# A change to a kernel

A Trainium2 kernel in raw Bass. Each change is traced through the code before it is run; then its result is given, and at the end why.

## The inputs

From the reference program:

~~~python
kernel_name = 'mk_gnn_preln_d4_gnn_r32_900d8f'
~~~

The reference program's inputs, by name, type and shape:

~~~text
x: float32 [256, 512]
src: int32 [4352]
dst: int32 [4352]
edge_weight: float32 [4352]
L0_gnn_W: float32 [512, 512]
L0_gnn_b: float32 [512]
L0_gnn_diffusion_weights: float32 [4]
L1_gnn_Ws: float32 [8, 512, 64]
L1_gnn_Wb: float32 [8, 64]
L1_gnn_a_w: float32 [8, 128]
L1_gnn_a_b: float32 [8]
L2_gnn_W_l: float32 [512, 512]
L2_gnn_b_l: float32 [512]
L2_gnn_W_r: float32 [512, 512]
L2_gnn_gamma: float32 [512]
L2_gnn_beta: float32 [512]
L3_gnn_weight: float32 [512, 512]
~~~

## The kernel

This version passes the check below. Parts that the changes do not touch are left out, as marked.

~~~python
from contextlib import ExitStack
import concourse.bass as bass
from concourse import mybir
ALU = mybir.AluOpType
ACT = mybir.ActivationFunctionType
F32 = mybir.dt.float32
BF16 = mybir.dt.bfloat16
F32R = mybir.dt.float32r
I32 = mybir.dt.int32
P = 128
EPS = 1e-5
SLOPE = 0.2
STEEP = 4.0
NO_EDGE = -1e30
FLOOR = -1e29
TINY = 1e-30
def gnn_program(nc: bass.Bass, x, edges, edge_w, w0, ws, wl_T, wr_T, w3_T, rows, cols, out):
    N, D = x.shape
    E = edge_w.shape[0] * edge_w.shape[1]
    H, DP = 8, 64
    NT = N // P
    KT = D // P
    ET = E // P
    PAIRS = ET // 2
    CHUNKS = [(0, 1), (1, 4), (4, 9), (9, 14), (14, PAIRS)]
    HP = H // 2
    HALF = H // 2
    ZB = 4
    CGB = 0
    with ExitStack() as ctx:
        def sb(name, shape, dt=F32):
            return ctx.enter_context(nc.sbuf_tensor(name, shape, dt))
        sems = {}
        def sem(name):
            sems[name] = ctx.enter_context(nc.semaphore(name))
            return sems[name]
# ... lines 37 to 42 left out
        node_id = sb("node_id", [P, N, 2], BF16)
        src_hot = sb("src_hot", [P, PAIRS, N, 2], BF16)
        dst_hot = sb("dst_hot", [P, PAIRS, N, 2], BF16)
        src_w = [sb(f"src_w{i}", [P, PAIRS, N, 2], BF16) for i in range(3)]
        xs = [sb(f"x{i}", [P, NT, D]) for i in range(2)]
        xs = [xs[i % 2] for i in range(5)]
        hs = [sb(f"h{i}", [P, NT, D]) for i in range(2)]
        hs = [hs[i % 2] for i in range(4)]
        hT = [sb(f"hT{i}", [P, KT, N]) for i in range(2)]
        hT = [hT[i % 2] for i in range(3)]
        aggT = [sb("aggT", [P, KT, N])] * 2
        w0_s, ws_s, wl_s, wr_s, w3_s = (sb(f"w_{n}", [P, KT, D]) for n in ("l0", "l1", "l2l", "l2r", "l3"))
        rows_s = sb("rows_s", [P, rows.shape[1]])
        cols_s = sb("cols_s", [P, cols.shape[1]])
        b0_b = rows_s[:, 0:D]
# ... lines 58 to 68 left out
        prod = [sb("prod", [P, KT, D])[:, :, :], probs[:, 4:8].rearrange("p h t n -> p h (t n)")]
        prod_b = [hs[1][:, j, :] for j in range(2)]
        v_s = sb("v_s", [P, KT + 1, 2, H])
        ident_r = sb("ident_r", [16, 16], F32R)
        wx = sb("wx", [P, NT, H, DP])
        cnt = sb("cnt", [P, NT, N])
        cnt_T = sb("cnt_T", [P, NT, N])
# ... lines 76 to 92 left out
        sd = sb("sd", [P, 4, NT])
        rs = sb("rs", [P, 4, NT])
        nmr = sb("nmr", [P, 4, NT])
        hwb = aggT[0][:].rearrange("p (t j) n -> p t (j n)", t=NT)
        tu = sb("tu", [P, NT, 2, H])
        tuT = [sb(f"tuT_{part}", [16, N], F32R) for part in ("high", "low")]
        zmax = sb("zmax", [P, NT, H])
# ... lines 100 to 113 left out
        bank = [ctx.enter_context(nc.psum_tensor(f"bank{i}", [P, 512], F32)) for i in range(8)]
        def halves(b):
            return bank[b][:, :].rearrange("p (a n) -> p a n", a=2)
        MIX = 4
        BY_DVE = (3, 5, 7)
        TB = (3, 6, 7)
        for name in ("ld_edges", "ld_ew", "ld_x0", "ld_x1", "ld_w0", "ld_ws", "ld_wl", "ld_wr",
                     "ld_w3", "ld_rows", "ld_cols", "node_ids", "ident_ok", "eye_ok", "eye_w_ok", "x2_beta", "identr_ok", "prod_ok", "zero_ok",
                     "edges_ok", "ew_ok", "hot_ok", "srcw0_ok", "srcw1_ok", "srcw2_ok",
                     "counts_pe", "cnt_dve", "cnt_act", "cntT_pe", "cntT_ok", "sym_ok", "dinv_ok", "rsum_ok", "y2s_ok",
                     "poly0_ok", "prod1_pe", "poly1_ok", "prod2_pe", "poly2_ok",
                     "mask_ok", "rdeg_ok", "rdegb_pe", "cntmean_ok",
                     "h0T_pe", "h0T_act", "h0T_act2", "hw_pe", "hwb_ok", "mix_pe", "mixrelu_ok", "sum0_ok", "nmean0_ok", "sq0_ok", "rs0_ok",
                     "v_ok", "vb_ok", "h1T_pe", "h1T_act", "h1T_dve", "tu_pe", "tu_ok", "tuT_pe", "tuT_ok", "tuT_lo",
                     "ub_pe", "zmax_ok", "top_ok", "smax_ok", "shift_ok", "wx_pe", "wx_ok",
                     "relu4_ok", "t4_ok", "leaky_ok", "exp_ok", "term_ok", "termT_pe", "probs_act", "probs_dve", "att_pe", "scaled_ok", "x2_ok",
                     "h2T_pe", "h2T_act", "h2T_dve", "agg2_pe", "agg2_act", "agg2_dve", "l2_pe", "relu_ok", "bn_ok", "bnsd_ok",
                     "bnaff_ok", "y_ok", "yT_pe", "weighed_pe", "wT_ok",
                     "agg3_pe", "agg3_act", "agg3_dve", "l3_pe", "x_ok", "warm_ok", "stored", "dve_own", "act_own", "pool_own"):
            sem(name)
        for layer in range(4):
            for name in ("mv", "sd", "nmr", "h_act", "h_dve"):
                sem(f"ln{layer}_{name}")
        S = sems
        block = ctx.enter_context(nc.Block())
        @block.sync
        def _(sp):
            sp.dma_start(edges_i[:], edges).then_inc(S["ld_edges"], 16)
            sp.dma_start(ew[:], edge_w).then_inc(S["ld_ew"], 16)
            sp.dma_start(xs[0][:, 0, :], x[0:P, :]).then_inc(S["ld_x0"], 16)
            sp.dma_start(xs[0][:, 1, :], x[P:N, :]).then_inc(S["ld_x1"], 16)
            sp.dma_start(w0_s[:], w0.rearrange("(k p) n -> p k n", p=P)).then_inc(S["ld_w0"], 16)
            sp.dma_start(rows_s[:], rows.broadcast_to([P, rows.shape[1]])).then_inc(S["ld_rows"], 16)
            sp.dma_start(cols_s[:], cols).then_inc(S["ld_cols"], 16)
            for dst, src, name in ((ws_s, ws, "ld_ws"),
                                   (wr_s, wr_T, "ld_wr"), (wl_s, wl_T, "ld_wl"), (w3_s, w3_T, "ld_w3")):
                sp.dma_start(dst[:], src.rearrange("(k p) n -> p k n", p=P)).then_inc(S[name], 16)
            for t in range(NT):
                sp.wait_ge(S["x_ok"], t + 1)
                sp.dma_start(out[t * P:(t + 1) * P, :], xs[4][:, t, :]).then_inc(S["stored"], 16)
            sp.wait_ge(S["stored"], 16 * NT)
        @block.gpsimd
        def _(pool):
            nc.gpsimd.memset(eps_s[:], EPS).then_inc(S["zero_ok"], 1)
            nc.gpsimd.iota(node_id[:], pattern=[[1, N], [0, 2]], base=0, channel_multiplier=0,
                           allow_small_or_imprecise_dtypes=True).then_inc(S["node_ids"], 1)
            nc.gpsimd.memset(ident[:], 0.0).then_inc(S["pool_own"], 1)
            nc.gpsimd.memset(eye[:], 0.0).then_inc(S["pool_own"], 1)
            pool.wait_ge(S["pool_own"], 2)
            pool.wait_ge(S["ld_ew"], 16)
            nc.gpsimd.tensor_copy(ew_part[:, 0, :], ew[:]).then_inc(S["ew_ok"], 1)
            pool.wait_ge(S["ew_ok"], 1)
            nc.gpsimd.tensor_tensor(ew_rest[:, 0, :], ew[:], ew_part[:, 0, :], ALU.subtract).then_inc(S["pool_own"], 1)
            pool.wait_ge(S["pool_own"], 3)
            nc.gpsimd.tensor_copy(ew_part[:, 1, :], ew_rest[:, 0, :]).then_inc(S["ew_ok"], 1)
            pool.wait_ge(S["ew_ok"], 2)
            nc.gpsimd.tensor_tensor(ew_lo32[:], ew_rest[:, 0, :], ew_part[:, 1, :], ALU.subtract).then_inc(S["ew_ok"], 1)
            pool.wait_ge(S["ew_ok"], 3)
            nc.gpsimd.affine_select(out=ident[:], in_=ident[:], compare_op=ALU.not_equal, fill=1.0, base=0,
                                    pattern=[[-1, P]], channel_multiplier=1).then_inc(S["ident_ok"], 1)
            pool.wait_ge(S["ident_ok"], 1)
            nc.gpsimd.affine_select(out=eye[:], in_=eye[:], compare_op=ALU.not_equal, fill=1.0, base=0,
                                    pattern=[[P, NT], [-1, N]], channel_multiplier=1).then_inc(S["eye_ok"], 1)
            pool.wait_ge(S["eye_ok"], 1)
            def middle_part(c):
                a, b = CHUNKS[c]
                pool.wait_ge(S["hot_ok"], 2 * c + 2)
                nc.gpsimd.tensor_tensor(
                    src_w[1][:, a:b], src_hot[:, a:b],
                    ew_part[:, 1, 2 * a:2 * b].rearrange("p (g i) -> p g i", i=2).unsqueeze(2).broadcast_to([P, b - a, N, 2]),
                    ALU.mult).then_inc(S["srcw1_ok"], 1)
                pool.wait_ge(S["srcw1_ok"], c + 1)
            def score_products(j):
                nc.gpsimd.tensor_tensor(prod[j], ws_s[:], a_b[:, j].unsqueeze(1).broadcast_to([P, KT, D]), ALU.mult
                                        ).then_inc(S["prod_ok"], 1)
                pool.wait_ge(S["prod_ok"], 2 * j + 1)
                nc.gpsimd.tensor_tensor(prod_b[j], wb_b, a_b[:, j], ALU.mult).then_inc(S["prod_ok"], 1)
                pool.wait_ge(S["prod_ok"], 2 * j + 2)
            for c in range(3):
                middle_part(c)
            pool.wait_ge(S["ld_rows"], 16)
            pool.wait_ge(S["ld_ws"], 16)
            score_products(0)
            score_products(1)
            middle_part(3)
            middle_part(4)
            for h in range(H):
                pool.wait_ge(S["relu4_ok"], h + 1)
                nc.gpsimd.tensor_tensor(term[h % ZB], term[h % ZB], z_s[h % ZB], ALU.add).then_inc(S["leaky_ok"], 1)
                pool.wait_ge(S["leaky_ok"], h + 1)
            for t, name in enumerate(("ln2_h_act", "ln2_h_dve")):
                pool.wait_ge(S[name], 1)
                if t:
                    pool.wait_ge(S["x2_beta"], t)
                nc.gpsimd.tensor_tensor(xs[2][:, t, :], xs[2][:, t, :], beta_b, ALU.add).then_inc(S["x2_beta"], 1)
        @block.scalar
        def _(act):
            def layernorm_act(layer):
                act.wait_ge(S[f"ln{layer}_mv"], NT)
                nc.scalar.activation(sd[:, layer, :], bmv[:, layer, :, 1], ACT.Sqrt, bias=eps_s[:, 0:1]).then_inc(S[f"ln{layer}_sd"], 1)
                act.wait_ge(S[f"ln{layer}_nmr"], 1)
                nc.scalar.activation(hs[layer][:, 0, :], xs[layer][:, 0, :], ACT.Relu, bias=nmr[:, layer, 0:1],
                                     scale=rs[:, layer, 0:1]).then_inc(S[f"ln{layer}_h_act"], 1)
            def weight_low(c):
                a, b = CHUNKS[c]
                act.wait_ge(S["hot_ok"], 2 * c + 2)
                for g in range(a, b):
                    for i in range(2):
                        last = nc.scalar.activation(src_w[2][:, g, :, i], src_hot[:, g, :, i], ACT.Copy,
                                                    scale=ew_lo32[:, 2 * g + i:2 * g + i + 1])
                last.then_inc(S["srcw2_ok"], 1)
# ... lines 225 to 240 left out
            for t, name in enumerate(("ln0_h_act", "ln0_h_dve")):
                nc.scalar.activation(hs[0][:, t, :], xs[0][:, t, :], ACT.Relu, bias=nmr[:, 0, t:t + 1],
                                     scale=rs[:, 0, t:t + 1]).then_inc(S[name], 1)
            for j in range(2):
                act.wait_ge(S["h0T_pe"], j + 1)
                nc.scalar.copy(hT[0][:, 2 * j:2 * j + 2, :], halves(4 + j)).then_inc(S["h0T_act"], 1)
            weight_low(1)
            act.wait_ge(S["counts_pe"], 2)
            nc.scalar.copy(cnt[:, 1, :], bank[1][:, 0:N]).then_inc(S["cnt_act"], 1)
            act.wait_ge(S["ld_rows"], 16)
            act.wait_ge(S["eye_ok"], 1)
            for j in (2, 1):
                nc.scalar.activation(eye_w[j], eye[:], ACT.Copy, scale=dw_b[:, j:j + 1]).then_inc(S["eye_w_ok"], 1)
            weight_low(2)
            weight_low(3)
            weight_low(4)
            act.wait_ge(S["dinv_ok"], 1)
            for t in range(NT):
                act.wait_ge(S["mix_pe"], t + 1)
                nc.scalar.activation(xs[1][:, t, :], bank[MIX + t][:], ACT.Relu, scale=dinv[:, t:t + 1]).then_inc(S["mixrelu_ok"], 1)
            layernorm_act(1)
            act.wait_ge(S["h1T_pe"], 1)
            nc.scalar.copy(hT[1][:, 0:2, :], halves(4)).then_inc(S["h1T_act"], 1)
            nc.scalar.activation(warm[:], eps_s[:], ACT.Exp).then_inc(S["warm_ok"], 1)
            act.wait_ge(S["tuT_pe"], 1)
            nc.scalar.copy(tuT[0][:], bank[3][0:16, 0:N]).then_inc(S["tuT_ok"], 1)
            def steep_side(h):
                act.wait_ge(S["zmax_ok"], NT * h + NT)
# ... lines 269 to 281 left out
            def sources_first(h):
                act.wait_ge(S["termT_pe"], h + 1)
                nc.scalar.copy(probs[:, h], halves(TB[h % len(TB)])).then_inc(S["probs_act"], 1)
            act.wait_ge(S["t4_ok"], 1)
            steep_side(0)
            steep_side(1)
            for h in range(H):
# ... lines 289 to 291 left out
                if h and h - 1 not in BY_DVE:
                    sources_first(h - 1)
            nc.scalar.activation(warm[:], eps_s[:], ACT.Sqrt).then_inc(S["warm_ok"], 1)
            layernorm_act(2)
            act.wait_ge(S["h2T_pe"], 1)
            nc.scalar.copy(hT[2][:, 0:2, :], halves(4)).then_inc(S["h2T_act"], 1)
            act.wait_ge(S["agg2_pe"], 1)
            nc.scalar.copy(aggT[0][:, 0:2, :], halves(0)).then_inc(S["agg2_act"], 1)
            for m in range(KT):
                act.wait_ge(S["l2_pe"], m + 1)
                nc.scalar.activation(r_s[:, m, :], bank[4 + m][:, 0:N], ACT.Relu,
                                     bias=cols_s[:, CGB + m:CGB + m + 1]).then_inc(S["relu_ok"], 1)
                act.wait_ge(S["bn_ok"], m + 1)
                nc.scalar.activation(bn_sd[:, m:m + 1], bn2[:, m, 1:2], ACT.Sqrt, bias=eps_s[:, 0:1]).then_inc(S["bnsd_ok"], 1)
            layernorm_act(3)
            act.wait_ge(S["weighed_pe"], 1)
            nc.scalar.copy(weighted_T[:], halves(2)).then_inc(S["wT_ok"], 1)
            act.wait_ge(S["agg3_pe"], 1)
            nc.scalar.copy(aggT[1][:, 0:2, :], halves(4)).then_inc(S["agg3_act"], 1)
        @block.vector
        def _(dve):
            own = [0]
            def then(ins):
                own[0] += 1
                ins.then_inc(S["dve_own"], 1)
                dve.wait_ge(S["dve_own"], own[0])
            def layernorm_stats(layer, ready):
                for t in range(NT):
                    ready(t)
                    then(nc.vector.bn_stats(bst[:, layer, t, :], xs[layer][:, t, :]))
                    nc.vector.bn_aggr(bmv[:, layer, t, :], bst[:, layer, t, :]).then_inc(S[f"ln{layer}_mv"], 1)
            def layernorm_apply(layer):
                dve.wait_ge(S[f"ln{layer}_sd"], 1)
                then(nc.vector.reciprocal(rs[:, layer, :], sd[:, layer, :]))
                nc.vector.scalar_tensor_tensor(out=nmr[:, layer, :], in0=bmv[:, layer, :, 0], scalar=-1.0, in1=rs[:, layer, :],
                                               op0=ALU.mult, op1=ALU.mult).then_inc(S[f"ln{layer}_nmr"], 1)
                dve.wait_ge(S[f"ln{layer}_nmr"], 1)
                then(nc.vector.tensor_scalar(hs[layer][:, 1, :], xs[layer][:, 1, :], rs[:, layer, 1:2], nmr[:, layer, 1:2],
                                             ALU.mult, ALU.add))
                nc.vector.tensor_scalar(hs[layer][:, 1, :], hs[layer][:, 1, :], 0.0, None, ALU.max).then_inc(S[f"ln{layer}_h_dve"], 1)
            def one_hot(hot, which, c):
                a, b = CHUNKS[c]
                idx = edges_bf[:, which, 2 * a:2 * b].rearrange("p (g i) -> p g i", i=2)
                nc.vector.tensor_tensor(hot[:, a:b], idx.unsqueeze(2).broadcast_to([P, b - a, N, 2]),
                                        node_id[:].unsqueeze(1).broadcast_to([P, b - a, N, 2]), ALU.is_equal).then_inc(S["hot_ok"], 1)
            def weight_high(c):
                a, b = CHUNKS[c]
                dve.wait_ge(S["hot_ok"], 2 * c + 2)
                part = ew_part[:, 0, 2 * a:2 * b].rearrange("p (g i) -> p g i", i=2)
                nc.vector.tensor_tensor(src_w[0][:, a:b], src_hot[:, a:b], part.unsqueeze(2).broadcast_to([P, b - a, N, 2]),
                                        ALU.mult).then_inc(S["srcw0_ok"], 1)
            dve.wait_ge(S["ld_edges"], 16)
            then(nc.vector.tensor_copy(edges_bf[:], edges_i[:]))
            dve.wait_ge(S["node_ids"], 1)
            for c in range(len(CHUNKS)):
                one_hot(dst_hot, 1, c)
                one_hot(src_hot, 0, c)
                if c == 2:
                    dve.wait_ge(S["ln0_sd"], 1)
                    then(nc.vector.reciprocal(rs[:, 0, :], sd[:, 0, :]))
                    nc.vector.tensor_tensor(nmr[:, 0, :], nmean0[:], rs[:, 0, :], ALU.mult).then_inc(S["ln0_nmr"], 1)
            dve.wait_ge(S["ew_ok"], 1)
            weight_high(0)
            weight_high(1)
            weight_high(2)
            def score_vectors(j):
                dve.wait_ge(S["prod_ok"], 2 * j + 2)
                nc.vector.tensor_reduce(v_s[:, 0:KT, j, :], prod[j].rearrange("p k (h d) -> p k h d", d=DP),
                                        mybir.AxisListType.X, ALU.add).then_inc(S["v_ok"], 1)
                nc.vector.tensor_reduce(v_s[:, KT, j, :], prod_b[j].rearrange("p (h d) -> p h d", d=DP),
                                        mybir.AxisListType.X, ALU.add).then_inc(S["v_ok"], 1)
            dve.wait_ge(S["counts_pe"], 1)
            nc.vector.tensor_copy(cnt[:, 0, :], bank[0][:, 0:N]).then_inc(S["cnt_dve"], 1)
            dve.wait_ge(S["cntT_pe"], 1)
            dve.wait_ge(S["cnt_dve"], 1)
# ... lines 367 to 400 left out
            for t in range(NT):
                nc.vector.scalar_tensor_tensor(out=poly[2][:, t, :], in0=eye[:, t, :], scalar=rsum_w0[:, t:t + 1], in1=halves(5)[:, t, :],
                                               op0=ALU.mult, op1=ALU.add).then_inc(S["poly2_ok"], 1)
            dve.wait_ge(S["hw_pe"], 1)
            nc.vector.tensor_tensor(hwb[:, 0, :], bank[6][:], b0_b, ALU.add).then_inc(S["hwb_ok"], 1)
            dve.wait_ge(S["hw_pe"], 2)
            nc.vector.tensor_tensor(hwb[:, 1, :], bank[7][:], b0_b, ALU.add).then_inc(S["hwb_ok"], 1)
            score_vectors(1)
            dve.wait_ge(S["v_ok"], 4)
            nc.vector.tensor_tensor(v_s[:, KT, 0, :], v_s[:, KT, 0, :], ab_b, ALU.add).then_inc(S["vb_ok"], 1)
            def residual_0(t):
                dve.wait_ge(S["mixrelu_ok"], t + 1)
                then(nc.vector.tensor_tensor(xs[1][:, t, :], xs[1][:, t, :], xs[0][:, t, :], ALU.add))
            layernorm_stats(1, residual_0)
            layernorm_apply(1)
            dve.wait_ge(S["h1T_pe"], 2)
            nc.vector.tensor_copy(hT[1][:, 2:4, :], halves(5)).then_inc(S["h1T_dve"], 1)
            weight_high(3)
            weight_high(4)
            dve.wait_ge(S["tu_pe"], 1)
            dve.wait_ge(S["vb_ok"], 1)
            nc.vector.tensor_tensor(tu[:].rearrange("p t j h -> p t (j h)"), bank[3][:, 0:32].rearrange("p (t c) -> p t c", t=NT),
                                    v_s[:, KT].rearrange("p j h -> p (j h)").unsqueeze(1).broadcast_to([P, NT, 2 * H]),
                                    ALU.add).then_inc(S["tu_ok"], 1)
            dve.wait_ge(S["cntT_ok"], 2 * NT)
            nc.vector.tensor_scalar(mask[:], cnt_T[:], 0.0, NO_EDGE, ALU.is_equal, ALU.mult).then_inc(S["mask_ok"], 1)
# ... lines 427 to 436 left out
            nc.vector.tensor_tensor(tuT[1][:], bank[3][0:16, 0:N], tuT[0][:].bitcast(F32), ALU.subtract).then_inc(S["tuT_lo"], 1)
# ... lines 438 to 467 left out
            def attention_out(half):
                hh = slice(HALF * half, HALF * half + HALF)
                dve.wait_ge(S["term_ok"], NT * HALF * (half + 1))
                then(nc.vector.tensor_scalar(den[:, :, hh], den[:, :, hh], TINY, None, ALU.max))
                then(nc.vector.reciprocal(rden[:, :, hh], den[:, :, hh]))
                cols_h = slice(half * HALF * DP, (half + 1) * HALF * DP)
                for dt in range(NT):
                    dve.wait_ge(S["att_pe"], NT * half + dt + 1)
                    nc.vector.tensor_tensor(
                        xs[2][:, dt, cols_h].rearrange("p (h d) -> p h d", d=DP), bank[dt][:, cols_h].rearrange("p (h d) -> p h d", d=DP),
                        rden[:, dt, hh].unsqueeze(2).broadcast_to([P, HALF, DP]), ALU.mult).then_inc(S["scaled_ok"], 1)
                for dt in range(NT):
                    dve.wait_ge(S["scaled_ok"], NT * half + dt + 1)
                    nc.vector.tensor_tensor(xs[2][:, dt, cols_h], xs[2][:, dt, cols_h], xs[1][:, dt, cols_h], ALU.add
                                            ).then_inc(S["x2_ok"], 1)
            dve.wait_ge(S["mask_ok"], 1)
            for h in range(2):
                for dt in range(NT):
                    masked_source(h, dt)
# ... lines 487 to 491 left out
            def sources_first(h):
                dve.wait_ge(S["termT_pe"], h + 1)
                nc.vector.tensor_copy(probs[:, h], halves(TB[h % len(TB)])).then_inc(S["probs_dve"], 1)
# ... lines 495 to 509 left out
            attention_out(1)
            layernorm_stats(2, lambda t: dve.wait_ge(S["x2_ok"], NT + t + 1))
            layernorm_apply(2)
            dve.wait_ge(S["h2T_pe"], 2)
            nc.vector.tensor_copy(hT[2][:, 2:4, :], halves(5)).then_inc(S["h2T_dve"], 1)
            dve.wait_ge(S["agg2_pe"], 2)
            nc.vector.tensor_copy(aggT[0][:, 2:4, :], halves(1)).then_inc(S["agg2_dve"], 1)
            for m in range(KT):
                dve.wait_ge(S["relu_ok"], m + 1)
                then(nc.vector.bn_stats(bn6[:, m, :], r_s[:, m, :]))
                nc.vector.bn_aggr(bn2[:, m, :], bn6[:, m, :]).then_inc(S["bn_ok"], 1)
                dve.wait_ge(S["bnsd_ok"], m + 1)
                one = slice(m, m + 1)
                then(nc.vector.reciprocal(bn_rs[:, one], bn_sd[:, one]))
# ... lines 524 to 529 left out
                then(nc.vector.tensor_tensor(xs[3][:, t, :], bank[t][:], xs[2][:, t, :], ALU.add))
            layernorm_stats(3, residual_2)
            layernorm_apply(3)
            dve.wait_ge(S["agg3_pe"], 2)
            nc.vector.tensor_copy(aggT[1][:, 2:4, :], halves(5)).then_inc(S["agg3_dve"], 1)
            for t in range(NT):
                dve.wait_ge(S["l3_pe"], t + 1)
                nc.vector.tensor_tensor(xs[4][:, t, :], bank[6 + t][:], xs[3][:, t, :], ALU.add).then_inc(S["x_ok"], 1)
        @block.tensor
        def _(pe):
            def project_1(t, a, b):
                for k in range(a, b):
                    last = nc.tensor.matmul(bank[6 + t][:], hT[1][:, k, t * P:(t + 1) * P], ws_s[:, k, :], start=(k == 0), stop=(k == KT - 1))
                if b == KT:
                    last.then_inc(S["wx_pe"], 1)
            def count_edges(c):
                pe.wait_ge(S["hot_ok"], 2 * c + 2)
                for g in range(*CHUNKS[c]):
                    for i in range(2):
                        for half in range(NT):
                            last = nc.tensor.matmul(bank[half][:, 0:N], src_hot[:, g, half * P:(half + 1) * P, i],
                                                    dst_hot[:, g, :, i], start=(g + i == 0), stop=(g == PAIRS - 1 and i == 1))
                            if g == PAIRS - 1 and i == 1:
                                last.then_inc(S["counts_pe"], 1)
            def weigh_edges(a, b):
                for e in range(a, b):
                    for c, (first, _) in enumerate(CHUNKS):
                        if e == a and 2 * CHUNKS[c][1] > a and 2 * first <= a or e == 2 * first:
                            for part in range(3):
                                pe.wait_ge(S[f"srcw{part}_ok"], c + 1)
                    for half in range(NT):
                        for part in range(3):
                            last = nc.tensor.matmul(halves(2)[:, half, :], dst_hot[:, e // 2, half * P:(half + 1) * P, e % 2],
                                                    src_w[part][:, e // 2, :, e % 2], start=(e + half + part == 0),
                                                    stop=(e == ET - 1 and part == 2), skip_group_check=True)
                if b == ET:
                    last.then_inc(S["weighed_pe"], 1)
            def transpose_h(layer, name):
                for t in range(NT):
                    pe.wait_ge(S[f"ln{layer}_" + ("h_act", "h_dve")[t]], 1)
                    for k in range(KT):
                        last = nc.tensor.transpose(halves(4 + k // 2)[:, k % 2, t * P:(t + 1) * P],
                                                   hs[layer][:, t, k * P:(k + 1) * P], ident[:])
                        if t == NT - 1 and k % 2:
                            last.then_inc(S[name], 1)
            def project_0(t, a, b):
                for k in range(a, b):
                    last = nc.tensor.matmul(bank[6 + t][:], hT[0][:, k, t * P:(t + 1) * P], w0_s[:, k, :], start=(k == 0), stop=(k == KT - 1))
                if b == KT:
                    last.then_inc(S["hw_pe"], 1)
            def row_of(bank_ap, col_of):
                for t in range(NT):
                    last = nc.tensor.matmul(bank_ap[:, t * P:(t + 1) * P], col_of(t).broadcast_to([P, P]), ident[:], start=True, stop=True)
                return last
# ... lines 584 to 588 left out
            def aggregate_T(layer, mat, banks, name):
                for k in range(KT):
                    for t in range(NT):
                        last = nc.tensor.matmul(halves(banks[k // 2])[:, k % 2, :], hs[layer][:, t, k * P:(k + 1) * P], mat[:, t, :],
                                                start=(t == 0), stop=(t == NT - 1))
                    if k % 2:
                        last.then_inc(S[name], 1)
# ... lines 596 to 626 left out
            weigh_edges(0, 8)
            transpose_h(1, "h1T_pe")
            weigh_edges(8, 10)
            pe.wait_ge(S["h1T_act"], 1)
            pe.wait_ge(S["h1T_dve"], 1)
            pe.wait_ge(S["v_ok"], 4)
            for t in range(NT):
                for k in range(KT):
                    last = nc.tensor.matmul(bank[3][:, 16 * t:16 * t + 16], hT[1][:, k, t * P:(t + 1) * P], v_s[:, k].rearrange("p j h -> p (j h)"), start=(k == 0), stop=(k == KT - 1))
            last.then_inc(S["tu_pe"], 1)
            pe.wait_ge(S["ld_ws"], 16)
            project_1(0, 0, 1)
            pe.wait_ge(S["tu_ok"], 1)
            for t in range(NT):
                last = nc.tensor.transpose(bank[3][0:16, t * P:(t + 1) * P], tu[:, t].rearrange("p j h -> p (j h)"), ident[:])
            last.then_inc(S["tuT_pe"], 1)
            project_1(0, 1, 2)
            pe.wait_ge(S["tuT_lo"], 1)
            pe.wait_ge(S["identr_ok"], 1)
            def source_rows(g):
# ... lines 647 to 697 left out
            weigh_edges(18, 25)
            transpose_h(2, "h2T_pe")
            aggregate_T(2, cnt_mean, (0, 1), "agg2_pe")
            pe.wait_ge(S["h2T_act"], 1)
            pe.wait_ge(S["h2T_dve"], 1)
            pe.wait_ge(S["ld_wr"], 16)
            pe.wait_ge(S["ld_wl"], 16)
            for m in range(KT):
                for n, (w, right) in enumerate(((wr_s, hT[2]), (wl_s, aggT[0]))):
                    if m == 0 and n == 1:
                        pe.wait_ge(S["agg2_act"], 1)
                        pe.wait_ge(S["agg2_dve"], 1)
                    for k in range(KT):
                        last = nc.tensor.matmul(bank[4 + m][:, 0:N], w[:, k, m * P:(m + 1) * P], right[:, k, :],
                                                start=(n == 0 and k == 0), stop=(n == 1 and k == KT - 1))
                last.then_inc(S["l2_pe"], 1)
            weigh_edges(25, 29)
            for m in range(KT):
# ... lines 716 to 722 left out
            pe.wait_ge(S["ln3_h_act"], 1)
            pe.wait_ge(S["ln3_h_dve"], 1)
            aggregate_T(3, weighted_T, (4, 5), "agg3_pe")
            pe.wait_ge(S["agg3_act"], 1)
            pe.wait_ge(S["ld_w3"], 16)
            for t in range(NT):
                for k in range(KT):
                    if t == 0 and k == 2:
                        pe.wait_ge(S["agg3_dve"], 1)
                    last = nc.tensor.matmul(bank[6 + t][:], aggT[1][:, k, t * P:(t + 1) * P], w3_s[:, k, :], start=(k == 0), stop=(k == KT - 1))
                last.then_inc(S["l3_pe"], 1)
def kernel(x, src, dst, edge_weight, L0_gnn_W, L0_gnn_b, L0_gnn_diffusion_weights, L1_gnn_Ws, L1_gnn_Wb, L1_gnn_a_w,
           L1_gnn_a_b, L2_gnn_W_l, L2_gnn_b_l, L2_gnn_W_r, L2_gnn_gamma, L2_gnn_beta, L3_gnn_weight):
    import numpy as np
    import concourse.bacc as bacc
    from concourse.bass_utils import run_bass_kernel_spmd
    def a(v):
        return np.asarray(v)
    p, d = 128, x.shape[1]
    ws = a(L1_gnn_Ws)
    heads = ws.shape[0]
    dp = ws.shape[2]
    cols = np.concatenate([a(L2_gnn_b_l).reshape(d // p, p).T, a(L2_gnn_gamma).reshape(d // p, p).T], axis=1)
    rows = np.concatenate([a(L0_gnn_b), a(L1_gnn_Wb).reshape(-1), a(L0_gnn_diffusion_weights), a(L1_gnn_a_b),
                           a(L2_gnn_beta), a(L1_gnn_a_w).reshape(heads, 2, dp).transpose(1, 0, 2).reshape(-1)])[None, :]
    arrays = {
        "x": a(x),
        "edges": np.stack([a(src).reshape(p, -1), a(dst).reshape(p, -1)], axis=1),
        "edge_w": a(edge_weight).reshape(p, -1),
        "w0": a(L0_gnn_W),
        "ws": ws.transpose(1, 0, 2).reshape(d, heads * dp),
        "wl_T": a(L2_gnn_W_l).T, "wr_T": a(L2_gnn_W_r).T, "w3_T": a(L3_gnn_weight).T,
        "rows": rows, "cols": cols,
    }
    arrays = {f"in_{k}": np.ascontiguousarray(v) for k, v in arrays.items()}
    nc = bacc.Bacc("TRN2", target_bir_lowering=False, num_devices=1)
    ins = [nc.dram_tensor(k, v.shape, mybir.dt.from_np(v.dtype), kind="ExternalInput").ap() for k, v in arrays.items()]
    out = nc.dram_tensor("out", x.shape, F32, kind="ExternalOutput").ap()
    gnn_program(nc, *ins, out)
    done = run_bass_kernel_spmd(nc, [arrays], core_ids=[0])
    return done.results[0]["out"]
~~~

## The check

Each version is built for the chip and then run in the instruction-level simulator with its race detector on. The run must end, and the outputs must be finite and agree with the reference within bounds. A version can fail by a data race, a semaphore race, a deadlock, NaN or inf, wrong values, a read of memory that it has not written, or a refusal by the build. The simulator fills memory that was never written with NaN and refuses most reads of bytes that still belong to an earlier tile. The race detector takes semaphore waits and drains, with what follows from them, as order. Queue order serves between TensorE's matmuls and transposes, except in the row-tile case below; on another engine it does not order a compute instruction's write after an earlier compute instruction's read, whatever the distance. It also counts as data races, when nothing orders them, two engines on one PSUM bank and 32-partition quadrant, reads included; two matmuls from different row tiles of one tiling mode into one bank and quadrant; and two Pool instructions in which different Q7 cores both read or both write the same 16 partitions, the cores being counted from each operand's start partition. A wait on an engine's compute instruction covers its earlier compute instructions. Most reads of SBUF or PSUM bytes last written under another tensor's name are refused, padding included.

## Change 1, to the kernel above

~~~diff
--- before.py
+++ after.py
@@ -26,6 +26,7 @@
     HP = H // 2
     HALF = H // 2
     ZB = 4
+    PIECES = [(0, 0, D), (1, 0, D // 2), (1, D // 2, D)]
     CGB = 0
     with ExitStack() as ctx:
         def sb(name, shape, dt=F32):
@@ -43,15 +44,18 @@
         node_id = sb("node_id", [P, N, 2], BF16)
         src_hot = sb("src_hot", [P, PAIRS, N, 2], BF16)
         dst_hot = sb("dst_hot", [P, PAIRS, N, 2], BF16)
-        src_w = [sb(f"src_w{i}", [P, PAIRS, N, 2], BF16) for i in range(3)]
+        src_w = [src_hot] + [sb(f"src_w{i}", [P, PAIRS, N, 2], BF16) for i in (1, 2)]
         xs = [sb(f"x{i}", [P, NT, D]) for i in range(2)]
         xs = [xs[i % 2] for i in range(5)]
         hs = [sb(f"h{i}", [P, NT, D]) for i in range(2)]
         hs = [hs[i % 2] for i in range(4)]
-        hT = [sb(f"hT{i}", [P, KT, N]) for i in range(2)]
-        hT = [hT[i % 2] for i in range(3)]
-        aggT = [sb("aggT", [P, KT, N])] * 2
-        w0_s, ws_s, wl_s, wr_s, w3_s = (sb(f"w_{n}", [P, KT, D]) for n in ("l0", "l1", "l2l", "l2r", "l3"))
+        h0T = sb("h0T", [P, KT, N])
+        agg2T = sb("agg2T", [P, KT, N])
+        w0_s, ws_s, wl_s, w3_s = (sb(f"w_{n}", [P, KT, D]) for n in ("l0", "l1", "l2l", "l3"))
+        wr_s = ws_s
+        w_part = [sb(f"w_{part}", [P, KT, D], F32R) for part in ("high", "low")]
+        xT_part = [sb(f"xT_{part}", [P, KT, N], F32R) for part in ("high", "low")]
+        THREE = ((0, 0), (0, 1), (1, 0))
         rows_s = sb("rows_s", [P, rows.shape[1]])
         cols_s = sb("cols_s", [P, cols.shape[1]])
         b0_b = rows_s[:, 0:D]
@@ -69,6 +73,7 @@
         prod = [sb("prod", [P, KT, D])[:, :, :], probs[:, 4:8].rearrange("p h t n -> p h (t n)")]
         prod_b = [hs[1][:, j, :] for j in range(2)]
         v_s = sb("v_s", [P, KT + 1, 2, H])
+        v_part = [sb(f"v_{part}", [P, KT, 2 * H], F32R) for part in ("high", "low")]
         ident_r = sb("ident_r", [16, 16], F32R)
         wx = sb("wx", [P, NT, H, DP])
         cnt = sb("cnt", [P, NT, N])
@@ -93,7 +98,7 @@
         sd = sb("sd", [P, 4, NT])
         rs = sb("rs", [P, 4, NT])
         nmr = sb("nmr", [P, 4, NT])
-        hwb = aggT[0][:].rearrange("p (t j) n -> p t (j n)", t=NT)
+        hwb = agg2T[:].rearrange("p (t j) n -> p t (j n)", t=NT)
         tu = sb("tu", [P, NT, 2, H])
         tuT = [sb(f"tuT_{part}", [16, N], F32R) for part in ("high", "low")]
         zmax = sb("zmax", [P, NT, H])
@@ -119,17 +124,17 @@
         TB = (3, 6, 7)
         for name in ("ld_edges", "ld_ew", "ld_x0", "ld_x1", "ld_w0", "ld_ws", "ld_wl", "ld_wr",
                      "ld_w3", "ld_rows", "ld_cols", "node_ids", "ident_ok", "eye_ok", "eye_w_ok", "x2_beta", "identr_ok", "prod_ok", "zero_ok",
-                     "edges_ok", "ew_ok", "hot_ok", "srcw0_ok", "srcw1_ok", "srcw2_ok",
+                     "edges_ok", "ew_ok", "hot_ok", "srcw0_ok", "counted", "srcw1_ok", "srcw2_ok",
                      "counts_pe", "cnt_dve", "cnt_act", "cntT_pe", "cntT_ok", "sym_ok", "dinv_ok", "rsum_ok", "y2s_ok",
                      "poly0_ok", "prod1_pe", "poly1_ok", "prod2_pe", "poly2_ok",
                      "mask_ok", "rdeg_ok", "rdegb_pe", "cntmean_ok",
                      "h0T_pe", "h0T_act", "h0T_act2", "hw_pe", "hwb_ok", "mix_pe", "mixrelu_ok", "sum0_ok", "nmean0_ok", "sq0_ok", "rs0_ok",
-                     "v_ok", "vb_ok", "h1T_pe", "h1T_act", "h1T_dve", "tu_pe", "tu_ok", "tuT_pe", "tuT_ok", "tuT_lo",
+                     "v_ok", "vb_ok", "h1T_pe", "h1T_hi", "h1T_lo", "ws_hi", "ws_lo", "wr_hi", "wr_lo", "w3_hi", "w3_lo", "l2r_pe", "v_hi", "v_lo", "tu_pe", "tu_ok", "tuT_pe", "tuT_ok", "tuT_lo",
                      "ub_pe", "zmax_ok", "top_ok", "smax_ok", "shift_ok", "wx_pe", "wx_ok",
                      "relu4_ok", "t4_ok", "leaky_ok", "exp_ok", "term_ok", "termT_pe", "probs_act", "probs_dve", "att_pe", "scaled_ok", "x2_ok",
-                     "h2T_pe", "h2T_act", "h2T_dve", "agg2_pe", "agg2_act", "agg2_dve", "l2_pe", "relu_ok", "bn_ok", "bnsd_ok",
+                     "h2T_pe", "h2T_hi", "h2T_lo", "agg2_pe", "agg2_act", "agg2_dve", "l2_pe", "relu_ok", "bn_ok", "bnsd_ok",
                      "bnaff_ok", "y_ok", "yT_pe", "weighed_pe", "wT_ok",
-                     "agg3_pe", "agg3_act", "agg3_dve", "l3_pe", "x_ok", "warm_ok", "stored", "dve_own", "act_own", "pool_own"):
+                     "agg3_pe", "agg3_hi", "agg3_lo", "l3_pe", "x_ok", "warm_ok", "stored", "dve_own", "act_own", "pool_own"):
             sem(name)
         for layer in range(4):
             for name in ("mv", "sd", "nmr", "h_act", "h_dve"):
@@ -145,13 +150,14 @@
             sp.dma_start(w0_s[:], w0.rearrange("(k p) n -> p k n", p=P)).then_inc(S["ld_w0"], 16)
             sp.dma_start(rows_s[:], rows.broadcast_to([P, rows.shape[1]])).then_inc(S["ld_rows"], 16)
             sp.dma_start(cols_s[:], cols).then_inc(S["ld_cols"], 16)
-            for dst, src, name in ((ws_s, ws, "ld_ws"),
-                                   (wr_s, wr_T, "ld_wr"), (wl_s, wl_T, "ld_wl"), (w3_s, w3_T, "ld_w3")):
+            for dst, src, name in ((ws_s, ws, "ld_ws"), (wl_s, wl_T, "ld_wl"), (w3_s, w3_T, "ld_w3"), (wr_s, wr_T, "ld_wr")):
+                if name == "ld_wr":
+                    sp.wait_ge(S["ws_lo"], 1)
                 sp.dma_start(dst[:], src.rearrange("(k p) n -> p k n", p=P)).then_inc(S[name], 16)
-            for t in range(NT):
-                sp.wait_ge(S["x_ok"], t + 1)
-                sp.dma_start(out[t * P:(t + 1) * P, :], xs[4][:, t, :]).then_inc(S["stored"], 16)
-            sp.wait_ge(S["stored"], 16 * NT)
+            for i, (t, a, b) in enumerate(PIECES):
+                sp.wait_ge(S["x_ok"], i + 1)
+                sp.dma_start(out[t * P:(t + 1) * P, a:b], xs[4][:, t, a:b]).then_inc(S["stored"], 16)
+            sp.wait_ge(S["stored"], 16 * len(PIECES))
         @block.gpsimd
         def _(pool):
             nc.gpsimd.memset(eps_s[:], EPS).then_inc(S["zero_ok"], 1)
@@ -195,17 +201,24 @@
             pool.wait_ge(S["ld_ws"], 16)
             score_products(0)
             score_products(1)
+            def low_weights(raw, high_ok, low_ok):
+                pool.wait_ge(S[high_ok], 1)
+                nc.gpsimd.tensor_tensor(w_part[1][:], raw[:], w_part[0][:].bitcast(F32), ALU.subtract).then_inc(S[low_ok], 1)
+                pool.wait_ge(S[low_ok], 1)
+            low_weights(ws_s, "ws_hi", "ws_lo")
             middle_part(3)
             middle_part(4)
             for h in range(H):
                 pool.wait_ge(S["relu4_ok"], h + 1)
                 nc.gpsimd.tensor_tensor(term[h % ZB], term[h % ZB], z_s[h % ZB], ALU.add).then_inc(S["leaky_ok"], 1)
                 pool.wait_ge(S["leaky_ok"], h + 1)
+            low_weights(wr_s, "wr_hi", "wr_lo")
             for t, name in enumerate(("ln2_h_act", "ln2_h_dve")):
                 pool.wait_ge(S[name], 1)
                 if t:
                     pool.wait_ge(S["x2_beta"], t)
                 nc.gpsimd.tensor_tensor(xs[2][:, t, :], xs[2][:, t, :], beta_b, ALU.add).then_inc(S["x2_beta"], 1)
+            low_weights(w3_s, "w3_hi", "w3_lo")
         @block.scalar
         def _(act):
             def layernorm_act(layer):
@@ -241,10 +254,10 @@
             for t, name in enumerate(("ln0_h_act", "ln0_h_dve")):
                 nc.scalar.activation(hs[0][:, t, :], xs[0][:, t, :], ACT.Relu, bias=nmr[:, 0, t:t + 1],
                                      scale=rs[:, 0, t:t + 1]).then_inc(S[name], 1)
+            weight_low(1)
             for j in range(2):
                 act.wait_ge(S["h0T_pe"], j + 1)
-                nc.scalar.copy(hT[0][:, 2 * j:2 * j + 2, :], halves(4 + j)).then_inc(S["h0T_act"], 1)
-            weight_low(1)
+                nc.scalar.copy(h0T[:, 2 * j:2 * j + 2, :], halves(4 + j)).then_inc(S["h0T_act"], 1)
             act.wait_ge(S["counts_pe"], 2)
             nc.scalar.copy(cnt[:, 1, :], bank[1][:, 0:N]).then_inc(S["cnt_act"], 1)
             act.wait_ge(S["ld_rows"], 16)
@@ -253,14 +266,17 @@
                 nc.scalar.activation(eye_w[j], eye[:], ACT.Copy, scale=dw_b[:, j:j + 1]).then_inc(S["eye_w_ok"], 1)
             weight_low(2)
             weight_low(3)
+            act.wait_ge(S["ld_ws"], 16)
+            nc.scalar.copy(w_part[0][:], ws_s[:]).then_inc(S["ws_hi"], 1)
             weight_low(4)
             act.wait_ge(S["dinv_ok"], 1)
             for t in range(NT):
                 act.wait_ge(S["mix_pe"], t + 1)
                 nc.scalar.activation(xs[1][:, t, :], bank[MIX + t][:], ACT.Relu, scale=dinv[:, t:t + 1]).then_inc(S["mixrelu_ok"], 1)
             layernorm_act(1)
-            act.wait_ge(S["h1T_pe"], 1)
-            nc.scalar.copy(hT[1][:, 0:2, :], halves(4)).then_inc(S["h1T_act"], 1)
+            for j in range(2):
+                act.wait_ge(S["h1T_pe"], j + 1)
+                nc.scalar.copy(xT_part[0][:, 2 * j:2 * j + 2, :], halves(4 + j)).then_inc(S["h1T_hi"], 1)
             nc.scalar.activation(warm[:], eps_s[:], ACT.Exp).then_inc(S["warm_ok"], 1)
             act.wait_ge(S["tuT_pe"], 1)
             nc.scalar.copy(tuT[0][:], bank[3][0:16, 0:N]).then_inc(S["tuT_ok"], 1)
@@ -292,11 +308,18 @@
                 if h and h - 1 not in BY_DVE:
                     sources_first(h - 1)
             nc.scalar.activation(warm[:], eps_s[:], ACT.Sqrt).then_inc(S["warm_ok"], 1)
+            act.wait_ge(S["ld_wr"], 16)
+            act.wait_ge(S["wx_pe"], NT)
+            nc.scalar.copy(w_part[0][:], wr_s[:]).then_inc(S["wr_hi"], 1)
             layernorm_act(2)
-            act.wait_ge(S["h2T_pe"], 1)
-            nc.scalar.copy(hT[2][:, 0:2, :], halves(4)).then_inc(S["h2T_act"], 1)
+            for j in range(2):
+                act.wait_ge(S["h2T_pe"], j + 1)
+                nc.scalar.copy(xT_part[0][:, 2 * j:2 * j + 2, :], halves(4 + j)).then_inc(S["h2T_hi"], 1)
             act.wait_ge(S["agg2_pe"], 1)
-            nc.scalar.copy(aggT[0][:, 0:2, :], halves(0)).then_inc(S["agg2_act"], 1)
+            nc.scalar.copy(agg2T[:, 0:2, :], halves(0)).then_inc(S["agg2_act"], 1)
+            act.wait_ge(S["ld_w3"], 16)
+            act.wait_ge(S["l2r_pe"], 1)
+            nc.scalar.copy(w_part[0][:], w3_s[:]).then_inc(S["w3_hi"], 1)
             for m in range(KT):
                 act.wait_ge(S["l2_pe"], m + 1)
                 nc.scalar.activation(r_s[:, m, :], bank[4 + m][:, 0:N], ACT.Relu,
@@ -306,8 +329,9 @@
             layernorm_act(3)
             act.wait_ge(S["weighed_pe"], 1)
             nc.scalar.copy(weighted_T[:], halves(2)).then_inc(S["wT_ok"], 1)
-            act.wait_ge(S["agg3_pe"], 1)
-            nc.scalar.copy(aggT[1][:, 0:2, :], halves(4)).then_inc(S["agg3_act"], 1)
+            for j in range(2):
+                act.wait_ge(S["agg3_pe"], j + 1)
+                nc.scalar.copy(xT_part[0][:, 2 * j:2 * j + 2, :], halves(4 + j)).then_inc(S["agg3_hi"], 1)
         @block.vector
         def _(dve):
             own = [0]
@@ -336,7 +360,12 @@
                                         node_id[:].unsqueeze(1).broadcast_to([P, b - a, N, 2]), ALU.is_equal).then_inc(S["hot_ok"], 1)
             def weight_high(c):
                 a, b = CHUNKS[c]
-                dve.wait_ge(S["hot_ok"], 2 * c + 2)
+                if c + 1 < len(CHUNKS):
+                    dve.wait_ge(S["counted"], c + 1)
+                else:
+                    dve.wait_ge(S["counts_pe"], NT)
+                dve.wait_ge(S["srcw1_ok"], c + 1)
+                dve.wait_ge(S["srcw2_ok"], c + 1)
                 part = ew_part[:, 0, 2 * a:2 * b].rearrange("p (g i) -> p g i", i=2)
                 nc.vector.tensor_tensor(src_w[0][:, a:b], src_hot[:, a:b], part.unsqueeze(2).broadcast_to([P, b - a, N, 2]),
                                         ALU.mult).then_inc(S["srcw0_ok"], 1)
@@ -353,7 +382,6 @@
             dve.wait_ge(S["ew_ok"], 1)
             weight_high(0)
             weight_high(1)
-            weight_high(2)
             def score_vectors(j):
                 dve.wait_ge(S["prod_ok"], 2 * j + 2)
                 nc.vector.tensor_reduce(v_s[:, 0:KT, j, :], prod[j].rearrange("p k (h d) -> p k h d", d=DP),
@@ -408,15 +436,21 @@
             score_vectors(1)
             dve.wait_ge(S["v_ok"], 4)
             nc.vector.tensor_tensor(v_s[:, KT, 0, :], v_s[:, KT, 0, :], ab_b, ALU.add).then_inc(S["vb_ok"], 1)
+            v_f = v_s[:, 0:KT].rearrange("p k j h -> p k (j h)")
+            nc.vector.tensor_copy(v_part[0][:], v_f).then_inc(S["v_hi"], 1)
             def residual_0(t):
                 dve.wait_ge(S["mixrelu_ok"], t + 1)
                 then(nc.vector.tensor_tensor(xs[1][:, t, :], xs[1][:, t, :], xs[0][:, t, :], ALU.add))
             layernorm_stats(1, residual_0)
+            dve.wait_ge(S["v_hi"], 1)
+            nc.vector.tensor_tensor(v_part[1][:], v_f, v_part[0][:].bitcast(F32), ALU.subtract).then_inc(S["v_lo"], 1)
             layernorm_apply(1)
-            dve.wait_ge(S["h1T_pe"], 2)
-            nc.vector.tensor_copy(hT[1][:, 2:4, :], halves(5)).then_inc(S["h1T_dve"], 1)
+            weight_high(2)
+            for j in range(2):
+                dve.wait_ge(S["h1T_hi"], j + 1)
+                nc.vector.tensor_tensor(xT_part[1][:, 2 * j:2 * j + 2, :], halves(4 + j), xT_part[0][:, 2 * j:2 * j + 2, :].bitcast(F32),
+                                        ALU.subtract).then_inc(S["h1T_lo"], 1)
             weight_high(3)
-            weight_high(4)
             dve.wait_ge(S["tu_pe"], 1)
             dve.wait_ge(S["vb_ok"], 1)
             nc.vector.tensor_tensor(tu[:].rearrange("p t j h -> p t (j h)"), bank[3][:, 0:32].rearrange("p (t c) -> p t c", t=NT),
@@ -480,6 +514,7 @@
                     dve.wait_ge(S["scaled_ok"], NT * half + dt + 1)
                     nc.vector.tensor_tensor(xs[2][:, dt, cols_h], xs[2][:, dt, cols_h], xs[1][:, dt, cols_h], ALU.add
                                             ).then_inc(S["x2_ok"], 1)
+            weight_high(4)
             dve.wait_ge(S["mask_ok"], 1)
             for h in range(2):
                 for dt in range(NT):
@@ -510,10 +545,12 @@
             attention_out(1)
             layernorm_stats(2, lambda t: dve.wait_ge(S["x2_ok"], NT + t + 1))
             layernorm_apply(2)
-            dve.wait_ge(S["h2T_pe"], 2)
-            nc.vector.tensor_copy(hT[2][:, 2:4, :], halves(5)).then_inc(S["h2T_dve"], 1)
+            for j in range(2):
+                dve.wait_ge(S["h2T_hi"], j + 1)
+                nc.vector.tensor_tensor(xT_part[1][:, 2 * j:2 * j + 2, :], halves(4 + j), xT_part[0][:, 2 * j:2 * j + 2, :].bitcast(F32),
+                                        ALU.subtract).then_inc(S["h2T_lo"], 1)
             dve.wait_ge(S["agg2_pe"], 2)
-            nc.vector.tensor_copy(aggT[0][:, 2:4, :], halves(1)).then_inc(S["agg2_dve"], 1)
+            nc.vector.tensor_copy(agg2T[:, 2:4, :], halves(1)).then_inc(S["agg2_dve"], 1)
             for m in range(KT):
                 dve.wait_ge(S["relu_ok"], m + 1)
                 then(nc.vector.bn_stats(bn6[:, m, :], r_s[:, m, :]))
@@ -530,16 +567,20 @@
                 then(nc.vector.tensor_tensor(xs[3][:, t, :], bank[t][:], xs[2][:, t, :], ALU.add))
             layernorm_stats(3, residual_2)
             layernorm_apply(3)
-            dve.wait_ge(S["agg3_pe"], 2)
-            nc.vector.tensor_copy(aggT[1][:, 2:4, :], halves(5)).then_inc(S["agg3_dve"], 1)
-            for t in range(NT):
-                dve.wait_ge(S["l3_pe"], t + 1)
-                nc.vector.tensor_tensor(xs[4][:, t, :], bank[6 + t][:], xs[3][:, t, :], ALU.add).then_inc(S["x_ok"], 1)
+            for j in range(2):
+                dve.wait_ge(S["agg3_hi"], j + 1)
+                nc.vector.tensor_tensor(xT_part[1][:, 2 * j:2 * j + 2, :], halves(4 + j), xT_part[0][:, 2 * j:2 * j + 2, :].bitcast(F32),
+                                        ALU.subtract).then_inc(S["agg3_lo"], 1)
+            for i, (t, a, b) in enumerate(PIECES):
+                dve.wait_ge(S["l3_pe"], i + 1)
+                nc.vector.tensor_tensor(xs[4][:, t, a:b], bank[6 + t][:, a:b], xs[3][:, t, a:b], ALU.add).then_inc(S["x_ok"], 1)
         @block.tensor
         def _(pe):
             def project_1(t, a, b):
                 for k in range(a, b):
-                    last = nc.tensor.matmul(bank[6 + t][:], hT[1][:, k, t * P:(t + 1) * P], ws_s[:, k, :], start=(k == 0), stop=(k == KT - 1))
+                    for i, (x_part, part) in enumerate(THREE):
+                        last = nc.tensor.matmul(bank[6 + t][:], xT_part[x_part][:, k, t * P:(t + 1) * P], w_part[part][:, k, :],
+                                                start=(k + i == 0), stop=(k == KT - 1 and i == 2))
                 if b == KT:
                     last.then_inc(S["wx_pe"], 1)
             def count_edges(c):
@@ -551,6 +592,8 @@
                                                     dst_hot[:, g, :, i], start=(g + i == 0), stop=(g == PAIRS - 1 and i == 1))
                             if g == PAIRS - 1 and i == 1:
                                 last.then_inc(S["counts_pe"], 1)
+                            elif g == CHUNKS[c][1] - 1 and i == 1 and half == NT - 1:
+                                last.then_inc(S["counted"], 1)
             def weigh_edges(a, b):
                 for e in range(a, b):
                     for c, (first, _) in enumerate(CHUNKS):
@@ -574,7 +617,7 @@
                             last.then_inc(S[name], 1)
             def project_0(t, a, b):
                 for k in range(a, b):
-                    last = nc.tensor.matmul(bank[6 + t][:], hT[0][:, k, t * P:(t + 1) * P], w0_s[:, k, :], start=(k == 0), stop=(k == KT - 1))
+                    last = nc.tensor.matmul(bank[6 + t][:], h0T[:, k, t * P:(t + 1) * P], w0_s[:, k, :], start=(k == 0), stop=(k == KT - 1))
                 if b == KT:
                     last.then_inc(S["hw_pe"], 1)
             def row_of(bank_ap, col_of):
@@ -627,14 +670,17 @@
             weigh_edges(0, 8)
             transpose_h(1, "h1T_pe")
             weigh_edges(8, 10)
-            pe.wait_ge(S["h1T_act"], 1)
-            pe.wait_ge(S["h1T_dve"], 1)
-            pe.wait_ge(S["v_ok"], 4)
+            pe.wait_ge(S["h1T_hi"], 2)
+            pe.wait_ge(S["h1T_lo"], 2)
+            pe.wait_ge(S["v_lo"], 1)
             for t in range(NT):
                 for k in range(KT):
-                    last = nc.tensor.matmul(bank[3][:, 16 * t:16 * t + 16], hT[1][:, k, t * P:(t + 1) * P], v_s[:, k].rearrange("p j h -> p (j h)"), start=(k == 0), stop=(k == KT - 1))
+                    for i, (x_part, part) in enumerate(THREE):
+                        last = nc.tensor.matmul(bank[3][:, 16 * t:16 * t + 16], xT_part[x_part][:, k, t * P:(t + 1) * P], v_part[part][:, k],
+                                                start=(k + i == 0), stop=(k == KT - 1 and i == 2))
             last.then_inc(S["tu_pe"], 1)
-            pe.wait_ge(S["ld_ws"], 16)
+            pe.wait_ge(S["ws_hi"], 1)
+            pe.wait_ge(S["ws_lo"], 1)
             project_1(0, 0, 1)
             pe.wait_ge(S["tu_ok"], 1)
             for t in range(NT):
@@ -698,18 +744,22 @@
             weigh_edges(18, 25)
             transpose_h(2, "h2T_pe")
             aggregate_T(2, cnt_mean, (0, 1), "agg2_pe")
-            pe.wait_ge(S["h2T_act"], 1)
-            pe.wait_ge(S["h2T_dve"], 1)
-            pe.wait_ge(S["ld_wr"], 16)
+            pe.wait_ge(S["h2T_hi"], 2)
+            pe.wait_ge(S["h2T_lo"], 2)
+            pe.wait_ge(S["wr_hi"], 1)
+            pe.wait_ge(S["wr_lo"], 1)
+            for m in range(KT):
+                for k in range(KT):
+                    for i, (x_part, part) in enumerate(THREE):
+                        last = nc.tensor.matmul(bank[4 + m][:, 0:N], w_part[part][:, k, m * P:(m + 1) * P], xT_part[x_part][:, k, :],
+                                                start=(k + i == 0), stop=False)
+            last.then_inc(S["l2r_pe"], 1)
+            pe.wait_ge(S["agg2_act"], 1)
+            pe.wait_ge(S["agg2_dve"], 1)
             pe.wait_ge(S["ld_wl"], 16)
             for m in range(KT):
-                for n, (w, right) in enumerate(((wr_s, hT[2]), (wl_s, aggT[0]))):
-                    if m == 0 and n == 1:
-                        pe.wait_ge(S["agg2_act"], 1)
-                        pe.wait_ge(S["agg2_dve"], 1)
-                    for k in range(KT):
-                        last = nc.tensor.matmul(bank[4 + m][:, 0:N], w[:, k, m * P:(m + 1) * P], right[:, k, :],
-                                                start=(n == 0 and k == 0), stop=(n == 1 and k == KT - 1))
+                for k in range(KT):
+                    last = nc.tensor.matmul(bank[4 + m][:, 0:N], wl_s[:, k, m * P:(m + 1) * P], agg2T[:, k, :], start=False, stop=(k == KT - 1))
                 last.then_inc(S["l2_pe"], 1)
             weigh_edges(25, 29)
             for m in range(KT):
@@ -723,13 +773,16 @@
             pe.wait_ge(S["ln3_h_act"], 1)
             pe.wait_ge(S["ln3_h_dve"], 1)
             aggregate_T(3, weighted_T, (4, 5), "agg3_pe")
-            pe.wait_ge(S["agg3_act"], 1)
-            pe.wait_ge(S["ld_w3"], 16)
-            for t in range(NT):
+            pe.wait_ge(S["w3_hi"], 1)
+            pe.wait_ge(S["w3_lo"], 1)
+            for t, a, b in PIECES:
                 for k in range(KT):
-                    if t == 0 and k == 2:
-                        pe.wait_ge(S["agg3_dve"], 1)
-                    last = nc.tensor.matmul(bank[6 + t][:], aggT[1][:, k, t * P:(t + 1) * P], w3_s[:, k, :], start=(k == 0), stop=(k == KT - 1))
+                    if t == 0 and k % 2 == 0:
+                        pe.wait_ge(S["agg3_hi"], k // 2 + 1)
+                        pe.wait_ge(S["agg3_lo"], k // 2 + 1)
+                    for i, (x_part, part) in enumerate(THREE):
+                        last = nc.tensor.matmul(bank[6 + t][:, a:b], xT_part[x_part][:, k, t * P:(t + 1) * P], w_part[part][:, k, a:b],
+                                                start=(k + i == 0), stop=(k == KT - 1 and i == 2))
                 last.then_inc(S["l3_pe"], 1)
 def kernel(x, src, dst, edge_weight, L0_gnn_W, L0_gnn_b, L0_gnn_diffusion_weights, L1_gnn_Ws, L1_gnn_Wb, L1_gnn_a_w,
            L1_gnn_a_b, L2_gnn_W_l, L2_gnn_b_l, L2_gnn_W_r, L2_gnn_gamma, L2_gnn_beta, L3_gnn_weight):
~~~

### Trace

1. Hunks, in order.
 - `PIECES` is added: (0,0,D), (1,0,D//2), (1,D//2,D).
 - `src_w[0]` becomes `src_hot`. `hT` is replaced by `h0T` and `xT_part`, and `aggT` by `agg2T`. `wr_s` becomes `ws_s`. `w_part`, `xT_part` and `v_part` are F32R pairs.
 - `hwb` views `agg2T`; semaphores are renamed or added (`counted`, `*_hi`, `*_lo`, `l2r_pe`).
 - SP: the `wr` load goes last, behind `ws_lo`. The store is in three pieces.
 - Pool: `low_weights` runs three times.
 - ACT: `weight_low(1)` is moved up; `w_part[0]` copies; `xT_part[0]` copies from banks 4 and 5.
 - DVE: `weight_high` has new waits and new places; `v_part`; `xT_part[1]`; the final add runs over `PIECES`.
 - PE: three-term matmuls, `counted`, a split layer 2, layer 3 over `PIECES`.

2. Space. With D = 512, N = 256 and KT = 4, `w_part` adds 16 KiB, `xT_part` 8, `h0T` 4 and `v_part` 0.5. What goes is `wr_s` 8, two `hT` 8, and `src_w0` at 1 KiB per pair with at least 15 pairs. `aggT` to `agg2T` is even. The net is a decrease.

3. Does the in-place `src_w[0]` destroy hots that are still needed? The readers in print are `count_edges`, `middle_part` and `weight_low`. `weight_high(c)` waits `counted` ≥ c+1, or `counts_pe` ≥ NT for c = 4, then `srcw1_ok` ≥ c+1 and `srcw2_ok` ≥ c+1. `counted` fires at g = `CHUNKS[c][1] - 1`, i = 1, half = 1: g = 0, 3, 8, 13. The last chunk takes the `counts_pe` branch instead, twice. Matmuls complete in program order, so each value covers its chunk's earlier reads. Input and output of the product have the same addresses, so no shifted overlap arises. The three waits cover all printed readers.

4. Can those waits form a cycle? All one-hots precede `weight_high(0)` on DVE, as does `ln0_nmr`. `weight_high(1)` needs `weight_low(1)`, which now sits before the `h0T_pe` waits, and `middle_part(1)`, early on Pool. PE's early order (lines 596 to 626) is left out. `weight_high(2)` comes after `layernorm_apply(1)`; PE's `weigh_edges(0, 8)` covers chunks 0 and 1 only (edges 0–7), then `transpose_h(1, ...)`, then `weigh_edges(8, 10)` needs chunk 2. DVE reaches `weight_high(2)` without waiting for that transpose, so no cycle there. `weight_high(3)` needs `middle_part(3)`, behind `low_weights(ws_s)`, behind `ws_hi`, which ACT issues after `weight_low(3)`: all earlier work. `weight_high(4)` precedes the attention work, while chunk 4 starts at edge 28, first met in `weigh_edges(25, 29)`. The printed chain has a forward order.

5. Is `ws_s` overwritten by the `wr` load too early? Its readers are `score_products` on Pool, the ACT copy (`ws_hi`), and the Pool subtract (`ws_lo`). SP has `sp.wait_ge(S["ws_lo"], 1)`; Pool's subtract waited for `ws_hi`, and the products precede it on Pool with their own waits. The reload is ordered. Later ACT waits `ld_wr` 16 before reading, and Pool follows through `wr_hi`.

6. `w_part` reuse. ACT's `wr` copy waits `wx_pe` ≥ NT; `project_1` raises it once per t, after PE waited for `ws_hi` and `ws_lo`, so the Pool reader of part 0 is covered as well. The `w3` copy waits `l2r_pe`, raised on the last of 4·4·3 = 48 matmuls, all after `wr_lo`. Pool's writes of part 1 follow `wr_hi` and `w3_hi`. Closed for both parts.

7. `xT_part`, banks 4 and 5. `transpose_h` raises its semaphore at t = 1, k = 1 (bank 4 finished) and k = 3 (bank 5). ACT copies bank 4+j after value j+1, and DVE subtracts from the same bank after `_hi` ≥ j+1. While DVE reads bank 4, ACT reads bank 5; at j = 1 DVE waits for ACT's second copy. PE waits for both `_hi` and `_lo` at 2 before its consumers. Overwriting in layer 2 follows `wx_pe`; in layer 3 it follows `agg3_pe`, which comes after the layer 2 matmuls on PE. Nothing collides here.

8. Operand legality. DVE subtracts take one PSUM input and one SBUF input. The Pool subtract is SBUF only. The F32R outputs feed F32R matmuls, with both operands of each matmul F32R. `tuT` already has F32R written by ACT and DVE; Pool writing F32R is new, and the Trainium skill does not say anything against it. The numbers: hi·hi + hi·lo + lo·hi leaves out only lo·lo, which is small.

9. Layer 2 groups. `start=(k + i == 0)` runs once for each of banks 4 to 7, with N = 256 columns. The `wl_s` matmuls use `start=False` on the same columns, so the bits are set and they add. Each bank has one open group. ACT reads bank 4+m after `l2_pe` m+1 while PE is at bank 5+m or beyond: separate banks. `agg2T` as `hwb` is last read by the mix matmuls, before `agg2_pe`. The sums are right.

10. The last PE loop, over `PIECES`. Trip 0: t = 0, bank 6, columns 0–511, `l3_pe` = 1. Trip 1: t = 1, bank 7, columns 0–255, `l3_pe` = 2. Trip 2: t = 1, again `bank[6 + t]` = bank 7, columns 256–511, `l3_pe` = 3. Does trip 2's `start` harm trip 1's result? The PSUM page of the Trainium skill says that `first_mm` clears bits over the bank and no data, and trip 1's group is already complete, so the values stay.

11. Who reads bank 7, and when? DVE: `dve.wait_ge(S["l3_pe"], i + 1)`, then `nc.vector.tensor_tensor(xs[4][:, t, a:b], bank[6 + t][:, a:b], ...)`. At i = 1 it waits for `l3_pe` ≥ 2 and reads bank 7, columns 0–255, on all 128 partitions. At that value PE has only finished trip 1; trip 2 has 4·3 = 12 matmuls that write bank 7, columns 256–511, on the same four quadrants. Does anything hold PE? The only waits in the loop stand under `if t == 0 and k % 2 == 0`, so trip 2 has none, and PE waits for no `x_ok`. Does anything hold DVE until value 3? No: i = 1 asks for 2. The read of trip 1 and the writes of trip 2 are unordered.

12. Do disjoint columns save it? The Trainium skill's PSUM page says that a collision goes by bank and 32-partition quadrant, whichever bytes are touched; disjoint columns of one bank collide, and the hardware does not arbitrate. The check likewise counts two engines on one bank and quadrant. Trip 0's read of bank 6 beside trip 1's writes of bank 7 is clean; only the second piece fails.

13. The store side: SP waits `x_ok` ≥ i+1 and sends exactly that piece, and the final wait is 48. No fault there.

14. Weighing: the earlier reuse of `src_hot`, `ws_s`, `w_part` and `xT_part` has closing waits in print, and no cycle appears in the printed order. The pair in step 11 lies entirely in printed lines and is unordered in every run: DVE's read of bank 7 after `l3_pe` = 2 against PE's third piece in bank 7. The forecast is a data race by PSUM bank conflict.

Verdict before the run: it fails with a data race (chance of passing: 4 in 100).

### Result

The version failed with a data race.

~~~text
PsumBankConflict: PSUM bank conflict (core 0): DVE READ(bank7) and the earlier PE WRITE(bank7) both use PSUM bank 7, partitions 0-31, and nothing orders them: the earlier instruction is PE instruction #576 and engine DVE is only synchronized with PE instructions through #564.
Prior Instruction I-1390 :  PE Matmult out=[dt.float32@bank7_set+256:[[512, 128], [1, 256]]] in=[dt.float32r@w_high_set+1792:[[2048, 128], [1, 256]], dt.float32r@xT_low_set+896:[[1024, 128], [1, 128]]] start_tensor_calc=False stop_tensor_calc=True tile_size=(128, 128) tile_position=(0, 0)  update:S[l3_pe]++1
Current Instruction I-691 : DVE TensorTensor wait:S[l3_pe]>=2 out=[dt.float32@x0_set+512:[[1024, 128], [1, 256]]] in=[dt.float32@bank7_set:[[512, 128], [1, 256]], dt.float32@x1_set+512:[[1024, 128], [1, 256]]] op=AluOpType.add  update:S[x_ok]++1
~~~

## Trying a fix

Step 11 found this fault. The DVE add I-691 waits for `l3_pe` >= 2 and reads bank 7, columns 0-255; PE instruction #576, I-1390, is the last of the 12 matmuls after #564 and writes the same bank at +256. The third piece needs another bank; bank 5 is already released by `agg3_hi` and `agg3_lo`.

~~~diff
--- before.py
+++ after.py
@@ -574,5 +574,5 @@
             for i, (t, a, b) in enumerate(PIECES):
                 dve.wait_ge(S["l3_pe"], i + 1)
-                nc.vector.tensor_tensor(xs[4][:, t, a:b], bank[6 + t][:, a:b], xs[3][:, t, a:b], ALU.add).then_inc(S["x_ok"], 1)
+                nc.vector.tensor_tensor(xs[4][:, t, a:b], bank[6 + t if a == 0 else 5][:, a:b], xs[3][:, t, a:b], ALU.add).then_inc(S["x_ok"], 1)
         @block.tensor
         def _(pe):
@@ -782,5 +782,5 @@
                         pe.wait_ge(S["agg3_lo"], k // 2 + 1)
                     for i, (x_part, part) in enumerate(THREE):
-                        last = nc.tensor.matmul(bank[6 + t][:, a:b], xT_part[x_part][:, k, t * P:(t + 1) * P], w_part[part][:, k, a:b],
+                        last = nc.tensor.matmul(bank[6 + t if a == 0 else 5][:, a:b], xT_part[x_part][:, k, t * P:(t + 1) * P], w_part[part][:, k, a:b],
                                                 start=(k + i == 0), stop=(k == KT - 1 and i == 2))
                 last.then_inc(S["l3_pe"], 1)
~~~

The three pieces now use banks 6, 7 and 5, so no add reads a bank that a later piece writes. In trip 0, at k = 2, PE waits for both readers of `halves(5)`, and its own earlier accumulation there is closed, so `start` may clear the bits. Semaphore counts and space stay as they are. The remaining risk is a fault hidden behind the first one, perhaps in the left-out lines; the printed reuse looks ordered. Chance of passing: 88 in 100.

The patched version passed the check.

The run confirms that the two edits clear the reported conflict and that no other fault stops the check; the patched version was not run on a chip. The patch cures the fault: bank 5 takes the third piece, with no wait added. It gives up no overlap and no part of the change, since the second add may still run beside the third piece. The printed code shows no other place to mend.

## Why change 1 failed

The deciding rule is in the Trainium skill's PSUM page and in the check: engines conflict by bank and 32-partition quadrant, so disjoint columns do not help. In the kernel before the change each `t` had its own bank and one `l3_pe` increment, so the read of one bank could run only beside writes to the other.

A chip would be harmed where the accesses overlap: by the PSUM page, a TensorE write beside a VectorE read raises `PSUM_COLLISION`, and the read mostly returns wrong data. Not run on a chip.

The trace in hindsight. The forecast was right, by the right cause; step 11 decided it, with step 12 ruling out the disjoint columns, and both hold.

Step 7 is false in "PE waits for both `_hi` and `_lo` at 2 before its consumers": in layer 3 PE waits for `k // 2 + 1`, so 1 at k = 0 and 2 at k = 2. Step 8 is false in "DVE subtracts take one PSUM input and one SBUF input": the `v_part[1]` subtract has two SBUF inputs.

Step 9's "last read by the mix matmuls" rests on left-out lines. The patched version keeps the in-place `src_hot`, the shared `ws_s` and the F32R parts, so the check accepts them there.

To carry over. When a matmul output is split into column pieces with a semaphore step per piece, check whether two pieces share a PSUM bank and a 32-partition quadrant: unless something orders the two, a reader on another engine released by the first can meet the writes of the second, whatever the columns.
